# A change to a kernel

A Trainium2 kernel in Tile for eight cores. Each change is traced through the code before it is run; then its result is given, and at the end why.

## The inputs

From the reference program:

~~~python
kernel_name = 'mk_recurrent_d2_jaxref_r4_41cfc6'
~~~

The reference program's inputs, by name, type and shape, before any split over the cores:

~~~text
L0_attn_x: bfloat16 [4, 1024, 256]
L0_attn_qkv_w: bfloat16 [256, 768]
L0_attn_qkv_b: bfloat16 [768]
L0_attn_proj_w: bfloat16 [256, 256]
L0_attn_proj_b: bfloat16 [256]
L0_attn_rel_bias: bfloat16 [127, 16]
L0_ffn_w_router: bfloat16 [256, 32]
L0_ffn_w_gate: bfloat16 [32, 256, 256]
L0_ffn_w_up: bfloat16 [32, 256, 256]
L0_ffn_w_down: bfloat16 [32, 256, 256]
L1_attn_Wq: bfloat16 [256, 256]
L1_attn_bq: bfloat16 [256]
L1_attn_Wk: bfloat16 [256, 256]
L1_attn_bk: bfloat16 [256]
L1_attn_Wv: bfloat16 [256, 256]
L1_attn_bv: bfloat16 [256]
L1_ffn_Wg: bfloat16 [256, 8]
L1_ffn_bg: bfloat16 [8]
L1_ffn_W1: bfloat16 [8, 256, 1024]
L1_ffn_b1: bfloat16 [8, 1024]
L1_ffn_W2: bfloat16 [8, 1024, 256]
L1_ffn_b2: bfloat16 [8, 256]
~~~

## The kernel

This version passes the check below.

~~~python
import numpy as np
import ml_dtypes
import concourse.bass as bass
import concourse.tile as tile
from concourse import mybir
F32 = mybir.dt.float32
BF = mybir.dt.bfloat16
U32 = mybir.dt.uint32
AF = mybir.ActivationFunctionType
OP = mybir.AluOpType
AX = mybir.AxisListType
GROUPS = [list(range(8))]
NB = 129
def input_shard_spec():
    ax = ("core_a", "core_b", "hbm")
    return {
        "L0_attn_x": (("core_a", "core_b"), "hbm", None),
        "L0_ffn_w_gate": (ax, None, None),
        "L0_ffn_w_up": (ax, None, None),
        "L0_ffn_w_down": (ax, None, None),
    }
def _consts():
    bf = ml_dtypes.bfloat16
    p = np.arange(128)
    ident = np.eye(128)
    ustrict = (p[:, None] < p[None, :]).astype(np.float64)
    uincl = (p[:, None] <= p[None, :]).astype(np.float64)
    nlow = -(p[:, None] >= p[None, :]).astype(np.float64)
    ones = np.ones((128, 128))
    seg = np.tile((np.arange(128) % 32 != 0)[None, :], (128, 1))
    iorow = np.repeat(np.arange(128)[None, :], 128, 0)
    ca = np.concatenate([ident, ones, iorow], 1).astype(bf)
    cb = np.concatenate([ustrict, uincl, nlow, seg], 1).astype(bf)
    bins = np.array(list(range(1, 128)) + [0, 128])
    e = np.arange(256)
    ang = 2 * np.pi * np.outer(e, bins) / 256
    Fr, Fi = np.cos(ang), -np.sin(ang)
    Fi[:, 127:] = 0
    Fm = np.concatenate([Fr, Fi], 1)
    fwd = Fm.reshape(2, 128, 258).transpose(1, 0, 2)
    wgt = np.where((bins == 0) | (bins == 128), 1.0, 2.0) / 256
    Ir = (np.cos(ang) * wgt).T
    Ii = (-np.sin(ang) * wgt).T[:127]
    inv = np.concatenate([Ir, Ii], 0).reshape(2, 128, 256).transpose(1, 0, 2)
    cf = np.concatenate([fwd.reshape(128, -1), inv.reshape(128, -1)], 1).astype(bf)
    ex = np.arange(32)
    core, e4 = ex // 4, ex % 4
    iota32 = np.tile(1.0 * ex, (128, 1))
    B1 = np.tile(1024.0 * e4 + 128 * core, (128, 1))
    B2 = np.tile(4096.0 + 32 * e4 - 128 - 1024 * e4, (128, 1))
    coef = np.tile(128.0 - 32 * np.arange(4), (128, 1))
    col = np.tile(np.arange(32.0), (128, 1))
    pp = p[:, None].astype(np.float64)
    mh = np.tile(np.array([-0.5] * 4 + [0.5, -1.0, 0, 0]), (128, 1))
    hmask = np.zeros((128, 8))
    for h in range(8):
        hmask[16 * h : 16 * h + 16, h] = 1
    cs = np.concatenate([iota32, B1, B2, coef, col, pp, mh, hmask], 1).astype(np.float32)
    pc = np.zeros((8, 128, 24), np.float32)
    for r in range(8):
        pc[r, :, 0:4] = 4 * r + np.arange(4)
        pc[r, :, 4:12] = np.arange(8) < r
        pc[r, :, 12:20] = (np.arange(8) == r - 1) * (r % 2)
    hsel = np.zeros((16, 16, 64))
    for h in range(16):
        hsel[h, h] = 1
    hsel = hsel.reshape(16, 1024).astype(bf)
    return ca, cb, cf, cs, pc, hsel
class _InOrder:
    def __init__(self, tc, engine):
        self._tc, self._engine = tc, engine
    def __getattr__(self, name):
        fn = getattr(self._engine, name)
        return lambda *a, **k: self._tc.keep_in_program_order(fn(*a, **k))
def kernel(tc, ins, outs):
    nc = tc.nc
    V, S, G, PE = (_InOrder(tc, e) for e in (nc.vector, nc.scalar, nc.gpsimd, nc.tensor))
    SP = nc.sync
    out = outs[0]
    ca_np, cb_np, cf_np, cs_np, pc_np, hsel_np = _consts()
    ca_d = nc.inline_tensor(ca_np, name="ca")
    cb_d = nc.inline_tensor(cb_np, name="cb")
    cf_d = nc.inline_tensor(cf_np, name="cf")
    cs_d = nc.inline_tensor(cs_np, name="cs")
    pc_d = nc.inline_tensor(pc_np, name="pc")
    hsel_d = nc.inline_tensor(hsel_np, name="hsel")
    y_all = nc.dram_tensor("y_all", [5, 8, 128, 256], BF)
    x_all = nc.dram_tensor("x_all", [128, 8, 1024], BF)
    with (
        tc.sbuf_pool(name="sb", bufs=1) as sb,
        tc.sbuf_pool(name="wk", bufs=2) as wk,
        tc.psum_pool(name="pg", bufs=4) as pg,
        tc.psum_pool(name="pb", bufs=2) as pb,
    ):
        def T(name, shape, dt=F32, tag=None):
            return sb.tile(shape, dt, name=name, tag=tag or name)
        def P1(shape=(128, 512), dt=F32):
            return pg.tile(list(shape), dt, name="pg1", tag="pg1")
        def P2(shape=(128, 1024), dt=F32):
            return pb.tile(list(shape), dt, name="pb1", tag="pb1")
        def AG(dst, src, pattern, stream, sizes=None):
            with tc.collective(replica_groups=GROUPS, shared_outs=[dst], sems=1, stream=stream) as cc:
                (recv,) = cc.sems
                inc = cc.remote_dma_broadcast_einops(dst, src, remote_sem=recv, repeat=pattern)
                cc.wait_inc(recv, inc, acquire=[dst])
        x_sb = T("x_sb", [128, 4, 256], BF)
        wr = T("wr", [128, 2, 32], BF)
        ca = T("ca", [128, 384], BF)
        cb = T("cb", [128, 512], BF)
        cs = T("cs", [128, cs_np.shape[1]])
        pc = T("pc", [128, 24])
        xin = ins["L0_attn_x"][:, :, :].rearrange("b (c p) d -> p (b c) d", p=128)
        SP.dma_start(out=x_sb[:], in_=xin)
        nc.scalar.dma_start(out=ca[:], in_=ca_d[:, :])
        SP.dma_start(out=wr[:], in_=ins["L0_ffn_w_router"][:, :].rearrange("(k p) e -> p k e", p=128))
        nc.scalar.dma_start(out=cs[:], in_=cs_d[:, :])
        wqkv = T("wqkv", [128, 2, 768], BF)
        nc.scalar.dma_start(out=wqkv[:], in_=ins["L0_attn_qkv_w"][:, :].rearrange("(k p) e -> p k e", p=128))
        bq6 = T("bq6", [6, 128], BF)
        pid = SP.partition_id()
        SP.dma_start(out=pc[:], in_=pc_d[bass.ds(pid, 1), :, :].rearrange("o p k -> p (o k)"))
        SP.dma_start(out=cb[:], in_=cb_d[:, :])
        SP.dma_start(out=bq6[:], in_=ins["L0_attn_qkv_b"][:].rearrange("(m p) -> m p", p=128))
        relT = T("relT", [64, 64, 16], BF)
        rb = ins["L0_attn_rel_bias"][:, :]
        SP.dma_start(out=relT[:].rearrange("q j h -> q (j h)"), in_=bass.AP(rb.tensor, rb.offset, [[16, 64], [1, 1024]]))
        hsel = T("hsel", [16, 1024], BF)
        SP.dma_start(out=hsel[:], in_=hsel_d[:, :])
        def hold(inst, after, why):
            tc.add_manual_dep(
                inst.ins, after.ins.name, mybir.DependencyInfo(mybir.DependencyClass.Sync, mybir.DependencyReason.DATA), reason=why
            )
        wg = T("wg", [128, 4, 2, 256], BF)
        wu = T("wu", [128, 4, 2, 256], BF)
        wd = T("wd", [128, 4, 2, 256], BF)
        wp = T("wp", [128, 2, 256], BF)
        bp = T("bp", [1, 256], BF)
        cf = T("cf", [128, cf_np.shape[1]], BF)
        fwd = cf[:, 0:516].rearrange("p (k n) -> p k n", k=2)
        inv = cf[:, 516:1028].rearrange("p (k n) -> p k n", k=2)
        whr = T("whr", [128, 3, 2, 256], BF)
        bhr = T("bhr", [3, 256], BF)
        wg1 = T("wg1", [128, 2, 8], BF)
        bg1 = T("bg1", [1, 8], BF)
        b1r = T("b1r", [64, 128], BF)
        b2r = T("b2r", [8, 256], BF)
        W1 = T("W1", [128, 8, 2, 1024], BF)
        W2 = T("W2", [128, 8, 8, 256], BF)
        def load_l0(after):
            for t, n in ((wg, "gate"), (wu, "up"), (wd, "down")):
                i = SP.dma_start(out=t[:].rearrange("p e k f -> p (e k) f"), in_=ins["L0_ffn_w_" + n][:, :, :].rearrange("e (k p) f -> p (e k) f", p=128))
                hold(i, after, "behind the routing exchange")
            i = SP.dma_start(out=wp[:], in_=ins["L0_attn_proj_w"][:, :].rearrange("(k p) e -> p k e", p=128))
            hold(i, after, "behind the routing exchange")
            i = SP.dma_start(out=bp[:], in_=ins["L0_attn_proj_b"][:].unsqueeze(0))
            hold(i, after, "behind the routing exchange")
        def load_l1(after):
            chain = [after, after]
            def ld(o, i):
                d = SP.dma_start(out=o, in_=i)
                hold(d, chain[-2], "two loads in flight")
                chain.append(d)
            ld(cf[:], cf_d[:, :])
            for i, n in enumerate("qkv"):
                ld(whr[:, i], ins["L1_attn_W" + n][:, :].rearrange("(k p) d -> p k d", p=128))
                ld(bhr[i : i + 1, :], ins["L1_attn_b" + n][:].unsqueeze(0))
            ld(wg1[:], ins["L1_ffn_Wg"][:, :].rearrange("(k p) e -> p k e", p=128))
            ld(bg1[:], ins["L1_ffn_bg"][:].unsqueeze(0))
            ld(b1r[:], ins["L1_ffn_b1"][:, :].rearrange("e (t p) -> (e t) p", p=128))
            ld(b2r[:], ins["L1_ffn_b2"][:, :])
            for e in range(8):
                ld(W1[:, e], ins["L1_ffn_W1"][e].rearrange("(k p) f -> p k f", p=128))
                ld(W2[:, e], ins["L1_ffn_W2"][e].rearrange("(t p) d -> p t d", p=128))
        ident, ones, iorow = ca[:, 0:128], ca[:, 128:256], ca[:, 256:384]
        ustr, uinc, nlow, seg = (cb[:, 128 * i : 128 * i + 128] for i in range(4))
        iota32, B1, B2 = cs[:, 0:32], cs[:, 32:64], cs[:, 64:96]
        coef, colv, pv = cs[:, 96:100], cs[:, 100:132], cs[:, 132:133]
        mh, hmask = cs[:, 133:141], cs[:, 141:149]
        myexp, prior, carsel = pc[:, 0:4], pc[:, 4:12], pc[:, 12:20]
        mm, tp = PE.matmul, PE.transpose
        vB = T("vB", [128, 8, 8, 2, 17], BF)
        G.memset(vB[:], 0.0)
        for h2 in range(2):
            G.memset(vB[64 * h2 : 64 * h2 + 64, :, :, h2, 16], 1.0)
        exc = T("exc", [128, 5, 32], BF)
        G.memset(exc[:, 0, :], 0.0)
        bias = T("bias", [64, 16, 64], BF)
        G.tensor_copy(out=bias[:], in_=relT[:, ::-1, :].rearrange("q j h -> q h j"))
        i2 = T("i2", [64, 2, 64], BF)
        for w in range(2):
            G.tensor_copy(out=i2[:, w, :], in_=ident[0:64, 0:64])
        def transpose_all(src, nm, tag=None):
            dst = T(nm, [128, 2, 512], BF, tag=tag)
            for k in range(2):
                pt = P1((128, 1024), BF)
                for c in range(4):
                    tp(out=pt[:, c * 128 : c * 128 + 128], in_=src[:, c, k * 128 : k * 128 + 128], identity=ident)
                (S.copy if k else V.tensor_copy)(out=dst[:, k, :], in_=pt[:, 0:512])
            return dst
        one512 = T("one512", [1, 512], BF)
        V.memset(one512[:], 1.0)
        warm = T("warm", [1, 1])
        S.activation(out=warm[:], in_=one512[:, 0:1], func=AF.Sqrt)
        swp = P1()
        for k in range(2):
            mm(swp[:, 0:32], ones, wr[:, k, :], start=(k == 0), stop=(k == 1))
        ast = T("ast", [128, 4, 6])
        mv1 = T("mv1", [128, 4, 2])
        rs1 = T("rs1", [128, 4])
        for c in range(2):
            V.bn_stats(out=ast[:, c, :], in_=x_sb[:, c, :])
        wcn = T("wcn", [128, 2, 32])
        whl = T("whl", [128, 2, 2, 32], BF)
        for k in range(2):
            V.scalar_tensor_tensor(out=wcn[:, k], in0=swp[:, 0:32], scalar=-1.0 / 256, in1=wr[:, k], op0=OP.mult, op1=OP.add)
        V.tensor_copy(out=whl[:, :, 0, :], in_=wcn[:])
        V.tensor_tensor(out=whl[:, :, 1, :], in0=wcn[:], in1=whl[:, :, 0, :], op=OP.subtract)
        xT = T("xT", [128, 2, 512], BF)
        for k in range(2):
            pt = P1((128, 1024), BF)
            for c in range(4):
                tp(out=pt[:, c * 128 : c * 128 + 128], in_=x_sb[:, c, k * 128 : k * 128 + 128], identity=ident)
            (V.tensor_copy if k == 0 else S.copy)(out=xT[:, k, :], in_=pt[:, 0:512])
        for c in range(2, 4):
            V.bn_stats(out=ast[:, c, :], in_=x_sb[:, c, :])
        for c in range(4):
            V.bn_aggr(out=mv1[:, c, :], in_=ast[:, c, :])
        V.tensor_scalar(rs1[:], mv1[:, :, 1], 1e-5, None, OP.add)
        lgp = P1()
        lg = lgp[:, 0:128].rearrange("p (c e) -> p c e", c=4)
        for c in range(4):
            for k in range(2):
                for a in range(2):
                    mm(lg[:, c, :], xT[:, k, c * 128 : c * 128 + 128], whl[:, k, a, :], start=(k + a == 0), stop=(k + a == 2))
        mx8 = T("mx8", [128, 4, 8])
        ix8 = T("ix8", [128, 4, 8], U32)
        for c in range(4):
            V.max(out=mx8[:, c, :], in_=lg[:, c, :])
        for c in range(4):
            V.max_index(out=ix8[:, c, :], in_max=mx8[:, c, :], in_values=lg[:, c, :])
        pay = T("pay", [128, 4])
        V.tensor_copy(out=pay[:], in_=ix8[:, :, 0])
        ev = T("ev", [128, 8, 4])
        with tc.collective(replica_groups=GROUPS, shared_outs=[ev[:]], sems=1, stream="idx") as cc:
            (recv,) = cc.sems
            inc = cc.remote_dma_broadcast_einops(ev[:], pay[:], remote_sem=recv, repeat="R p f -> S p R f")
            S.activation(out=rs1[:], in_=rs1[:], func=AF.Sqrt)
            V.reciprocal(out=rs1[:], in_=rs1[:])
            xn = T("xn", [128, 4, 256], BF)
            for c in range(4):
                xn_last = V.tensor_scalar(xn[:, c, :], x_sb[:, c, :], mv1[:, c, 0:1], rs1[:, c : c + 1], OP.subtract, OP.mult)
            load_l0(xn_last)
            iox = T("iox", [128, 128, 32], BF)
            for q in range(4):
                S.copy(out=iox[:, :, 8 * q : 8 * q + 8], in_=iorow.unsqueeze(2).to_broadcast([128, 128, 8]))
            B432 = [128, 4, 32]
            oh = T("oh", B432, BF)
            tmp = T("tmp432", B432)
            V.tensor_tensor(
                out=oh[:], in0=iota32.unsqueeze(1).to_broadcast(B432), in1=pay[:].unsqueeze(2).to_broadcast(B432), op=OP.is_equal
            )
            for c in range(4):
                G.tensor_tensor(out=exc[:, c + 1, :], in0=exc[:, c, :], in1=oh[:, c, :], op=OP.add)
            cc.wait_inc(recv, inc, acquire=[ev[:]])
        with tc.collective(replica_groups=GROUPS, shared_outs=[x_all[:, :, :]], sems=1, stream="xall") as cc:
            (recv,) = cc.sems
            inc = cc.remote_dma_broadcast_einops(x_all[:, :, :], xn[:].rearrange("p c d -> p (c d)"), remote_sem=recv, repeat="R p f -> S p R f")
            bcol = T("bcol", [128, 6])
            pt = P1((128, 1024), BF)
            tp(out=pt[:, 0:6], in_=bq6[:], identity=ident[0:6, 0:6])
            V.tensor_scalar(bcol[:, 0:2], pt[:, 0:2], 0.25, None, OP.mult)
            V.tensor_copy(out=bcol[:, 2:6], in_=pt[:, 2:6])
            bvc = T("bvc", [128, 2], BF)
            V.tensor_copy(out=bvc[:], in_=pt[:, 4:6])
            xnT = transpose_all(xn, "xnT")
            qT = T("qT", [128, 2, 512], BF)
            kT = T("kT", [128, 2, 512], BF)
            kM = T("kM", [128, 2, 8, 8, 64], BF)
            def qk(m, o):
                pp_ = P1()
                cc_ = slice(o + m * 128, o + m * 128 + 128)
                for k in range(2):
                    mm(pp_[:], wqkv[:, k, cc_], xnT[:, k, :], start=(k == 0), stop=(k == 1))
                if o == 0:
                    S.activation(out=qT[:, m, :], in_=pp_[:], func=AF.Identity, scale=0.25, bias=bcol[:, m : m + 1])
                else:
                    S.activation(out=kT[:, m, :], in_=pp_[:], func=AF.Identity, bias=bcol[:, 2 + m : 3 + m])
            def kmask(engine, m, hs):
                ks = kT[:, m, :].rearrange("p (w k) -> p w k", w=8)
                for h in hs:
                    if engine is S:
                        S.activation(out=kM[:, m, :, h, :], in_=ks, func=AF.Copy, scale=hmask[:, h : h + 1])
                    else:
                        engine.tensor_scalar(kM[:, m, :, h, :], ks, hmask[:, h : h + 1], None, OP.mult)
            qk(0, 256)
            E3 = [128, 4, 32]
            evf = ev[:].rearrange("p r c -> p (r c)")
            MB = T("MB", [128, 2, 4, 32], BF)
            M = T("M", E3, BF)
            V.tensor_tensor(
                out=M[:], in0=evf.unsqueeze(1).to_broadcast(E3), in1=myexp.unsqueeze(2).to_broadcast(E3), op=OP.is_equal
            )
            Mf = M[:].rearrange("p e j -> p (e j)")
            sc = T("sc", [128, 128], BF)
            V.tensor_tensor_scan(out=sc[:], data0=seg, data1=Mf, initial=0.0, op0=OP.mult, op1=OP.add)
            posg = P1()
            mm(posg[:, 0:128], nlow, Mf, start=True, stop=False)
            mm(posg[:, 0:128], ones, sc[:], start=False, stop=True)
            pg3 = posg[:, 0:128].rearrange("p (e j) -> p e j", e=4)
            V.scalar_tensor_tensor(out=MB[:, 0], in0=pg3, scalar=160.0, in1=M[:], op0=OP.is_lt, op1=OP.mult)
            V.scalar_tensor_tensor(out=MB[:, 1], in0=pg3, scalar=128.0, in1=MB[:, 0], op0=OP.is_ge, op1=OP.mult)
            R2 = T("R2", E3)
            V.tensor_tensor(out=R2[:], in0=pg3, in1=MB[:, 0], op=OP.mult)
            R1 = T("R1", E3)
            V.tensor_tensor(out=R1[:], in0=MB[:, 1], in1=coef.unsqueeze(2).to_broadcast(E3), op=OP.mult)
            V.tensor_tensor(out=R2[:], in0=R2[:], in1=R1[:], op=OP.subtract)
            row = T("row", [128, 32], BF)
            with nc.allow_low_precision("rows below 128 are exact in bf16"):
                V.tensor_reduce(out=row[:], in_=R2[:].rearrange("p e j -> p j e"), axis=AX.X, op=OP.add)
            RH = T("RH", [128, 2, 2, 4, 32], BF)
            MB8 = MB[:].rearrange("p a e j -> p (a e) j")
            G.tensor_tensor(
                out=RH[:, 0].rearrange("p a e j -> p (a e) j"), in0=MB8, in1=colv.unsqueeze(1).to_broadcast([128, 8, 32]), op=OP.mult
            )
            G.tensor_scalar(RH[:, 1].rearrange("p a e j -> p (a e) j"), MB8, pv, None, OP.mult)
            OHs = T("OHs", [128, 128, 32], BF)
            for q in range(4):
                js = slice(8 * q, 8 * q + 8)
                V.tensor_tensor(
                    out=OHs[:, :, js], in0=iox[:, :, js], in1=row[:, js].unsqueeze(1).to_broadcast([128, 128, 8]), op=OP.is_equal
                )
            qk(0, 0)
            qk(1, 256)
            qk(1, 0)
            posp = P1()
            mm(posp[:, 0:160], ones, exc[:].rearrange("p c e -> p (c e)"), start=True, stop=False)
            mm(posp[:, 0:128], ustr, oh[:].rearrange("p c e -> p (c e)"), start=False, stop=True)
            pay2 = T("pay2", [128, 32])
            S.copy(out=pay2[:], in_=posp[:, 128:160])
            lposp = T("lposp", B432)
            S.copy(out=lposp[:], in_=posp[:, 0:128].rearrange("p (c e) -> p c e", c=4))
            kmask(V, 0, (0, 1, 2))
            kmask(S, 0, (3, 4, 5, 6))
            kmask(G, 0, (7,))
            idp = P1()
            for j in range(32):
                mm(
                    idp[:, 0:16],
                    OHs[:, :, j],
                    RH[:].rearrange("p h a e j -> p (h a e) j")[:, :, j],
                    start=(j == 0),
                    stop=(j == 31),
                )
            lo_ = T("lo_", [128, 8])
            V.tensor_scalar(lo_[:], idp[:, 8:16], 32.0, None, OP.mult)
            idl = T("idl", [128, 8])
            V.tensor_tensor(out=idl[:], in0=idp[:, 0:8], in1=lo_[:], op=OP.add)
            idx = T("idx", [128, 5], U32)
            ids = T("ids", [128, 1])
            V.tensor_reduce(out=ids[:], in_=idl[:, 4:8], axis=AX.X, op=OP.add)
            V.tensor_copy(out=idx[:, 4:5], in_=ids[:])
            V.tensor_tensor(out=idx[:, 0:4], in0=idl[:, 0:4], in1=idl[:, 4:8], op=OP.subtract)
            kmask(V, 1, (0, 1, 2, 3))
            kmask(G, 1, (4,))
            kmask(S, 1, (5, 6, 7))
            cc.wait_inc(recv, inc, acquire=[x_all[:, :, :]])
        xg = T("xg", [128, 5, 256], BF)
        xrows = x_all[:, :, :].rearrange("p r (c d) -> (p r c) d", c=4)
        for t in (4, 0, 1, 2, 3):
            gat = G.indirect_dma_start(
                out=xg[:, t, :], out_offset=None, in_=xrows, in_offset=bass.IndirectOffsetOnAxis(ap=idx[:, t : t + 1], axis=0)
            )
        load_l1(gat)
        ecnt = T("ecnt", [128, 8, 32])
        AG(ecnt[:], pay2[:], "R p f -> S p R f", "cnt")
        wv4 = wqkv[:, :, 512:768].rearrange("p k (a b d) -> p k b a d", a=8, b=2)
        def v_proj(wq):
            pp_ = P1()
            for w in range(4):
                ww = 4 * wq + w
                for h2 in range(2):
                    o_ = pp_[64 * h2 : 64 * h2 + 64, w * 128 : w * 128 + 128]
                    for k in range(2):
                        mm(o_, xnT[:, k, 64 * ww : 64 * ww + 64], wv4[:, k, h2], start=(k == 0), stop=(k == 1))
            for h2 in range(2):
                ps = slice(64 * h2, 64 * h2 + 64)
                S.copy(out=vB[ps, 4 * wq : 4 * wq + 4, :, h2, 0:16], in_=pp_[ps, :].rearrange("p (w a d) -> p w a d", w=4, a=8))
        bpp = T("bpp", [1, 256], BF)
        sO = T("sO", [128, 4, 256], BF)
        aoT = T("aoT", [128, 2, 512], BF)
        aob = T("aob", [128, 4, 256], BF)
        at = {}
        def a_scores(pr):
            sp = P2()
            at[pr] = {"sp": sp}
            for m in range(2):
                sl = sp[:, 512 * m : 512 * m + 512]
                for w2 in range(2):
                    w = 2 * pr + w2
                    mm(
                        sl[64 * w2 : 64 * w2 + 64, :],
                        qT[:, m, 64 * w : 64 * w + 64],
                        kM[:, m, w].rearrange("p h k -> p (h k)"),
                        start=True,
                        stop=False,
                    )
                mm(sl, i2[:].rearrange("p a b -> p (a b)"), bias[:, 8 * m : 8 * m + 8, :].rearrange("p h k -> p (h k)"), start=False, stop=True)
            smx = wk.tile([128, 16], BF, name="smx", tag="smx")
            with nc.allow_low_precision("softmax is invariant to the shift; bf16 max"):
                V.tensor_reduce(out=smx[:], in_=sp[:].rearrange("p (h k) -> p h k", h=16), axis=AX.X, op=OP.max, negate=True)
            at[pr]["smx"] = smx
        def a_exp(pr):
            sp, smx = at[pr]["sp"], at[pr]["smx"]
            ptm = P1((128, 1024), BF)
            tp(out=ptm[0:16, 0:128], in_=smx[:], identity=ident)
            mT = wk.tile([16, 128], BF, name="mT", tag="mT")
            V.tensor_copy(out=mT[:], in_=ptm[0:16, 0:128])
            for m in range(2):
                mm(sp[:, 512 * m : 512 * m + 512], mT[:], hsel[:, 512 * m : 512 * m + 512], start=False, stop=True, skip_group_check=True)
            pe_ = wk.tile([128, 1024], BF, name="pe_", tag="pe_")
            S.activation(out=pe_[:], in_=sp[:], func=AF.Exp)
            at[pr]["pe"] = pe_
        def a_tr(pr):
            pe_ = at[pr]["pe"]
            pt = P1((128, 1024), BF)
            for hp in range(8):
                tp(out=pt[:, hp * 128 : hp * 128 + 128], in_=pe_[:, hp * 128 : hp * 128 + 128], identity=ident)
            pT = wk.tile([128, 1024], BF, name="pT", tag="pT")
            V.tensor_copy(out=pT[:], in_=pt[:])
            at[pr]["pT"] = pT
        def a_av(pr):
            pT = at[pr]["pT"]
            op_ = P1()
            for w2 in range(2):
                w = 2 * pr + w2
                for hp in range(8):
                    mm(
                        op_[64 * w2 : 64 * w2 + 64, hp * 34 : hp * 34 + 34],
                        pT[:, hp * 128 + 64 * w2 : hp * 128 + 64 * w2 + 64],
                        vB[:, w, hp].rearrange("p a b -> p (a b)"),
                        start=True,
                        stop=True,
                    )
            o3 = op_[:, 0:272].rearrange("p (h d) -> p h d", h=16)
            rc = wk.tile([128, 16], F32, name="rc", tag="rc")
            V.reciprocal(out=rc[:], in_=o3[:, :, 16])
            V.tensor_tensor(
                out=aob[:, pr, :].rearrange("p (h d) -> p h d", h=16),
                in0=o3[:, :, 0:16],
                in1=rc[:].unsqueeze(2).to_broadcast([128, 16, 16]),
                op=OP.mult,
            )
        def a_proj(pr):
            pt2 = P1((128, 1024), BF)
            for k in range(2):
                tp(out=pt2[:, k * 128 : k * 128 + 128], in_=aob[:, pr, k * 128 : k * 128 + 128], identity=ident)
            S.copy(out=aoT[:, :, pr * 128 : pr * 128 + 128], in_=pt2[:, 0:256].rearrange("p (k n) -> p k n", k=2))
            pp_ = P1()
            for k in range(2):
                mm(pp_[:, 0:256], aoT[:, k, pr * 128 : pr * 128 + 128], wp[:, k, :], start=(k == 0), stop=False)
            mm(pp_[:, 0:256], one512[:, 0:128], bpp[:], start=False, stop=True)
            S.mul(out=sO[:, pr, :], in_=pp_[:, 0:256], mul=0.5)
        xgT = T("xgT", [128, 2, 4, 160], BF)
        y_sb = T("y_sb", [128, 5, 256], BF)
        hx = T("hx", [128, 4, 2, 160], BF)
        def x_tr(t):
            pt = P1((128, 1024), BF)
            for k in range(2):
                tp(out=pt[:, k * 128 : k * 128 + 128], in_=xg[:, t, k * 128 : k * 128 + 128], identity=ident)
            if t == 4:
                V.tensor_copy(out=xgT[:, :, :, 128:160], in_=pt[:, 0:256].rearrange("p (k e n) -> p k e n", k=2, e=4))
            else:
                V.tensor_copy(out=xgT[:, :, t, 0:128], in_=pt[:, 0:256].rearrange("p (k n) -> p k n", k=2))
        def f_up(e):
            gu2 = P2()
            gp, up = gu2[:, 0:512], gu2[:, 512:1024]
            for w, pp_ in ((wg, gp), (wu, up)):
                for f in range(2):
                    for k in range(2):
                        mm(pp_[:, f * 160 : f * 160 + 160], w[:, e, k, f * 128 : f * 128 + 128], xgT[:, k, e, :], start=(k == 0), stop=(k == 1))
            th = wk.tile([128, 320], F32, name="th", tag="th")
            S.activation(out=th[:], in_=gp[:, 0:320], func=AF.Tanh, scale=0.5)
            gu = wk.tile([128, 320], F32, name="gu", tag="gu")
            V.scalar_tensor_tensor(out=gu[:], in0=th[:], scalar=1.0, in1=gp[:, 0:320], op0=OP.add, op1=OP.mult)
            V.scalar_tensor_tensor(
                out=hx[:, e].rearrange("p f n -> p (f n)"), in0=gu[:], scalar=0.5, in1=up[:, 0:320], op0=OP.mult, op1=OP.mult
            )
        def f_down(e):
            yp = P1()
            for f in range(2):
                mm(yp[:, 0:256], hx[:, e, f, 0:128], wd[:, e, f, :], start=(f == 0), stop=(f == 1))
            S.copy(out=y_sb[:, e, :], in_=yp[:, 0:256])
        lpos = T("lpos", [128, 4])
        V.tensor_tensor(out=tmp[:], in0=oh[:], in1=lposp[:], op=OP.mult)
        V.tensor_reduce(out=lpos[:], in_=tmp[:], axis=AX.X, op=OP.add)
        b1s = T("b1s", [128, 4])
        b2s = T("b2s", [128, 4])
        for dst, Bx in ((b1s, B1), (b2s, B2)):
            V.tensor_tensor(out=tmp[:], in0=oh[:], in1=Bx.unsqueeze(1).to_broadcast(B432), op=OP.mult)
            V.tensor_reduce(out=dst[:], in_=tmp[:], axis=AX.X, op=OP.add)
        lm = T("lm", B432)
        V.tensor_tensor(out=lm[:], in0=lg, in1=mx8[:, :, 0:1].to_broadcast(B432), op=OP.subtract)
        zs = T("zs", [128, 4])
        for c in range(4):
            S.activation(out=lm[:, c, :], in_=lm[:, c, :], func=AF.Exp, scale=rs1[:, c : c + 1], accum_out=zs[:, c : c + 1])
        gate = T("gate", [128, 4])
        a_scores(0)
        a_scores(1)
        x_tr(4)
        a_exp(0)
        x_tr(0)
        f_up(0)
        v_proj(0)
        x_tr(1)
        f_up(1)
        f_down(0)
        v_proj(1)
        x_tr(2)
        f_up(2)
        f_down(1)
        a_exp(1)
        a_tr(0)
        x_tr(3)
        f_up(3)
        f_down(2)
        a_av(0)
        f_down(3)
        yo = P1()
        for e in range(4):
            for f in range(2):
                mm(yo[32 * e : 32 * e + 32, 0:256], hx[:, e, f, 128:160], wd[:, e, f, :], start=(f == 0), stop=(f == 1))
        S.copy(out=y_sb[:, 4, :], in_=yo[:, 0:256])
        ydst = [y_all[t, :, :, :] for t in range(5)]
        with tc.collective(replica_groups=GROUPS, shared_outs=ydst, sems=1, stream="y") as cc:
            (recv,) = cc.sems
            inc = 0
            for t in range(5):
                inc += cc.remote_dma_broadcast_einops(ydst[t], y_sb[:, t, :], remote_sem=recv, repeat="R p f -> S R p f")
            V.reciprocal(out=gate[:], in_=zs[:])
            pbm = T("pbm", [128, 32, 8])
            V.tensor_tensor(
                out=pbm[:], in0=ecnt[:].rearrange("p r e -> p e r"), in1=prior.unsqueeze(1).to_broadcast([128, 32, 8]), op=OP.mult
            )
            pbase = T("pbase", [128, 32])
            V.tensor_reduce(out=pbase[:], in_=pbm[:], axis=AX.X, op=OP.add)
            V.tensor_tensor(out=tmp[:], in0=oh[:], in1=pbase[:].unsqueeze(1).to_broadcast(B432), op=OP.mult)
            gpos = T("gpos", [128, 4])
            V.tensor_reduce(out=gpos[:], in_=tmp[:], axis=AX.X, op=OP.add)
            V.tensor_tensor(out=gpos[:], in0=gpos[:], in1=lpos[:], op=OP.add)
            ge = T("ge", [128, 4])
            V.scalar_tensor_tensor(out=ge[:], in0=gpos[:], scalar=160.0, in1=gate[:], op0=OP.is_lt, op1=OP.mult)
            V.tensor_scalar(gpos[:], gpos[:], 159.0, None, OP.min)
            hr = T("hr", [128, 4])
            V.scalar_tensor_tensor(out=hr[:], in0=gpos[:], scalar=128.0, in1=b2s[:], op0=OP.is_ge, op1=OP.mult)
            V.tensor_tensor(out=b1s[:], in0=gpos[:], in1=b1s[:], op=OP.add)
            hidx = T("hidx", [128, 4], U32)
            V.tensor_tensor(out=hidx[:], in0=hr[:], in1=b1s[:], op=OP.add)
            pp_ = P1()
            for k in range(2):
                mm(pp_[0:1, 0:256], bvc[:, k : k + 1], wp[:, k, :], start=(k == 0), stop=(k == 1))
            V.tensor_tensor(out=bpp[:], in0=pp_[0:1, 0:256], in1=bp[:], op=OP.add)
            a_scores(2)
            a_tr(1)
            a_scores(3)
            a_av(1)
            a_exp(2)
            a_proj(0)
            a_exp(3)
            a_tr(2)
            a_proj(1)
            a_av(2)
            a_tr(3)
            a_av(3)
            a_proj(2)
            a_proj(3)
            cc.wait_inc(recv, inc, acquire=ydst)
        yt = T("yt", [128, 4, 256], BF, tag="relT")
        yrows = y_all[:, :, :, :].rearrange("t r p d -> (t r p) d")
        for c in range(4):
            G.indirect_dma_start(
                out=yt[:, c, :], out_offset=None, in_=yrows, in_offset=bass.IndirectOffsetOnAxis(ap=hidx[:, c : c + 1], axis=0)
            )
        WF = T("WF", [128, 3, 2, 258], BF)
        bF = T("bF", [1, 3, 258], BF)
        bhT = T("bhT", [128, 2, 3], BF)
        def wfreq(i):
            for m in range(2):
                pp_ = P1()
                for k in range(2):
                    mm(pp_[:, 0:258], whr[:, i, k, m * 128 : m * 128 + 128], fwd[:, k, :], start=(k == 0), stop=(k == 1))
                S.copy(out=WF[:, i, m, :], in_=pp_[:, 0:258])
            pp_ = P1()
            for k in range(2):
                mm(pp_[0:1, 0:258], bhT[:, k, i : i + 1], fwd[:, k, :], start=(k == 0), stop=(k == 1))
            S.copy(out=bF[:, i, :], in_=pp_[0:1, 0:258])
        x2 = T("x2", [128, 4, 256], tag="wg")
        xn2 = T("xn2", [128, 4, 256], BF, tag="qT")
        x2T = T("x2T", [128, 2, 512], BF, tag="kT")
        bst = T("bst", [128, 4, 6])
        mv2 = T("mv2", [128, 4, 2])
        rs2 = T("rs2", [128, 4])
        nb2 = T("nb2", [128, 4])
        def x2_a(c):
            r = wk.tile([128, 256], F32, name="r", tag="r")
            V.scalar_tensor_tensor(out=r[:], in0=yt[:, c, :], scalar=ge[:, c : c + 1], in1=xn[:, c, :], op0=OP.mult, op1=OP.add)
            th2 = wk.tile([128, 256], F32, name="th2", tag="th2")
            S.activation(out=th2[:], in_=r[:], func=AF.Tanh, scale=0.5)
            rr[c] = (r, th2)
        def x2_b(c):
            r, th2 = rr[c]
            V.scalar_tensor_tensor(out=r[:], in0=th2[:], scalar=1.0, in1=r[:], op0=OP.add, op1=OP.mult)
            V.tensor_tensor(out=r[:], in0=r[:], in1=sO[:, c, :], op=OP.mult)
            V.tensor_tensor(out=x2[:, c, :], in0=r[:], in1=x_sb[:, c, :], op=OP.add)
            V.bn_stats(out=bst[:, c, :], in_=x2[:, c, :])
            V.bn_aggr(out=mv2[:, c, :], in_=bst[:, c, :])
            cc_ = slice(c, c + 1)
            G.tensor_scalar(rs2[:, cc_], mv2[:, cc_, 1], 1e-5, None, OP.add)
            G.tensor_tensor(out=rs2[:, cc_], in0=rs2[:, cc_], in1=mh[:, 0:1], op=OP.pow)
            G.tensor_scalar(nb2[:, cc_], mv2[:, cc_, 0], rs2[:, cc_], -1.0, OP.mult, OP.mult)
        def x2_c(c):
            cc_ = slice(c, c + 1)
            S.activation(out=xn2[:, c, :], in_=x2[:, c, :], func=AF.Identity, scale=rs2[:, cc_], bias=nb2[:, cc_])
            pt = P1((128, 1024), BF)
            for k in range(2):
                tp(out=pt[:, k * 128 : k * 128 + 128], in_=xn2[:, c, k * 128 : k * 128 + 128], identity=ident)
            V.tensor_copy(out=x2T[:, :, c * 128 : c * 128 + 128], in_=pt[:, 0:256].rearrange("p (k n) -> p k n", k=2))
        rr = {}
        pt = P1((128, 1024), BF)
        for k in range(2):
            tp(out=pt[:, 4 * k : 4 * k + 3], in_=bhr[:, k * 128 : k * 128 + 128], identity=ident[0:3, 0:3])
        S.copy(out=bhT[:], in_=pt[:, 0:8].rearrange("p (k n) -> p k n", k=2)[:, :, 0:3])
        b1T = T("b1T", [128, 64])
        pt = P1((128, 1024), BF)
        tp(out=pt[:, 0:64], in_=b1r[:], identity=ident[0:64, 0:64])
        S.copy(out=b1T[:], in_=pt[:, 0:64])
        for i in range(3):
            wfreq(i)
        x2_a(0)
        x2_a(1)
        x2_b(0)
        x2_a(2)
        x2_b(1)
        x2_c(0)
        x2_a(3)
        x2_b(2)
        x2_c(1)
        x2_b(3)
        x2_c(2)
        x2_c(3)
        glp = P1()
        gl = glp[:, 0:32].rearrange("p (c e) -> p c e", c=4)
        for c in range(4):
            for k in range(2):
                mm(gl[:, c, :], x2T[:, k, c * 128 : c * 128 + 128], wg1[:, k, :], start=(k == 0), stop=False)
            mm(gl[:, c, :], one512[:, 0:128], bg1[:], start=False, stop=True)
        B48 = [128, 4, 8]
        l1 = T("l1", B48)
        V.tensor_copy(out=l1[:], in_=gl)
        m8 = T("m8", B48)
        i8 = T("i8", B48, U32)
        for c in range(4):
            V.max(out=m8[:, c, :], in_=l1[:, c, :])
        for c in range(4):
            V.max_index(out=i8[:, c, :], in_max=m8[:, c, :], in_values=l1[:, c, :])
        pe1 = T("pe1", B48)
        V.tensor_tensor(out=pe1[:], in0=m8[:], in1=m8[:, :, 0:1].to_broadcast(B48), op=OP.subtract)
        S.activation(out=pe1[:], in_=pe1[:], func=AF.Exp)
        z1 = T("z1", [128, 4])
        V.tensor_reduce(out=z1[:], in_=pe1[:], axis=AX.X, op=OP.add)
        if2 = T("if2", [128, 4, 2])
        V.tensor_copy(out=if2[:], in_=i8[:, :, 0:2])
        den = T("den", [128, 4])
        V.tensor_scalar(den[:], pe1[:, :, 1], 1.0, None, OP.add)
        V.scalar_tensor_tensor(out=den[:], in0=z1[:], scalar=1e-8, in1=den[:], op0=OP.mult, op1=OP.add)
        V.reciprocal(out=den[:], in_=den[:])
        w12 = T("w12", [128, 4, 2])
        V.tensor_tensor(out=w12[:], in0=pe1[:, :, 0:2], in1=den[:].unsqueeze(2).to_broadcast([128, 4, 2]), op=OP.mult)
        cw = T("cw", B48)
        ok = [T("ok0", B48), T("ok1", B48)]
        for k in range(2):
            V.tensor_tensor(
                out=ok[k][:],
                in0=iota32[:, 0:8].unsqueeze(1).to_broadcast(B48),
                in1=if2[:, :, k : k + 1].to_broadcast(B48),
                op=OP.is_equal,
            )
            V.tensor_tensor(out=ok[k][:], in0=ok[k][:], in1=w12[:, :, k : k + 1].to_broadcast(B48), op=OP.mult)
        V.tensor_tensor(out=cw[:], in0=ok[0][:], in1=ok[1][:], op=OP.add)
        cwb = T("cwb", B48, BF)
        V.tensor_copy(out=cwb[:], in_=cw[:])
        cwT = T("cwT", [8, 512], BF)
        acc = T("acc", [128, 4, 256], tag="wu")
        def second_bias():
            pt = P1((128, 1024), BF)
            for c in range(4):
                tp(out=pt[0:8, c * 128 : c * 128 + 128], in_=cwb[:, c, :], identity=ident)
            V.tensor_copy(out=cwT[:], in_=pt[0:8, 0:512])
            for c in range(4):
                pp_ = P1()
                mm(pp_[:, 0:256], cwT[:, c * 128 : c * 128 + 128], b2r[:], start=True, stop=True)
                V.tensor_copy(out=acc[:, c, :], in_=pp_[:, 0:256])
        f = T("f", [128, 4, 3, 2, NB], BF, tag="vB")
        hr_ = T("hr_", [128, 4, 5, NB], tag="kM")
        mag, raw = hr_[:, :, 0:3, :], hr_[:, :, 3:5, :]
        xk = T("xk", [128, 4, 2, NB], BF, tag="aob")
        s1 = T("s1", [128, 4, 256], BF, tag="wd")
        def cmul(dst, a, b, conj):
            ta = wk.tile([128, 2, NB], F32, name="ta", tag="th")
            tb = wk.tile([128, 2, NB], F32, name="tb", tag="gu")
            V.tensor_tensor(out=ta[:], in0=a, in1=b, op=OP.mult)
            V.tensor_tensor(out=tb[:, 0, :], in0=a[:, 0, :], in1=b[:, 1, :], op=OP.mult)
            V.tensor_tensor(out=tb[:, 1, :], in0=a[:, 1, :], in1=b[:, 0, :], op=OP.mult)
            V.tensor_tensor(out=dst[:, 0, :], in0=ta[:, 0, :], in1=ta[:, 1, :], op=OP.add if conj else OP.subtract)
            V.tensor_tensor(out=dst[:, 1, :], in0=tb[:, 1, :], in1=tb[:, 0, :], op=OP.subtract if conj else OP.add)
        xk2 = lambda c: xk[:, c].rearrange("p a n -> p (a n)")
        def freq(c, i):
            pp_ = P1()
            for k in range(2):
                mm(pp_[:, 0:258], x2T[:, k, c * 128 : c * 128 + 128], WF[:, i, k, :], start=(k == 0), stop=False)
            mm(pp_[:, 0:258], one512[:, 0:128], bF[:, i, :], start=False, stop=True)
            S.copy(out=f[:, c, i].rearrange("p a n -> p (a n)"), in_=pp_[:, 0:258])
            if i == 2:
                sq = wk.tile([128, 3, 2, NB], F32, name="sq", tag="pe_")
                V.tensor_tensor(out=sq[:], in0=f[:, c], in1=f[:, c], op=OP.mult)
                V.tensor_tensor(out=mag[:, c], in0=sq[:, :, 0, :], in1=sq[:, :, 1, :], op=OP.add)
                cmul(raw[:, c], f[:, c, 1], f[:, c, 2], False)
        def units():
            mflat = mag[:].rearrange("p c b n -> p c (b n)")
            S.activation(out=mflat, in_=mflat, func=AF.Sqrt)
            V.tensor_scalar(mflat, mflat, 1e-8, None, OP.add)
            V.tensor_tensor(out=mag[:, :, 1, :], in0=mag[:, :, 1, :], in1=mag[:, :, 2, :], op=OP.mult)
            V.reciprocal(out=mag[:, :, 1, :], in_=mag[:, :, 1, :])
            for c in range(4):
                V.tensor_tensor(out=xk[:, c], in0=raw[:, c], in1=mag[:, c, 1, :].unsqueeze(1).to_broadcast([128, 2, NB]), op=OP.mult)
        def units_q():
            V.reciprocal(out=mag[:, :, 0, :], in_=mag[:, :, 0, :])
        tall = T("tall", [128, 8, 2])
        cd = T("cd", [128, 2, 2, 128], BF)
        def carry():
            totp = P1()
            for b in range(2):
                for c in range(4):
                    mm(totp[:, b : b + 1], xk2(c)[:, 128 * b : 128 * b + 128], ones[:, 0:1], start=(c == 0), stop=(c == 3))
            tot = T("tot", [128, 2])
            V.tensor_copy(out=tot[:], in_=totp[:, 0:2])
            AG(tall[:], tot[:], "R p f -> S p R f", "car")
            cm = T("cm", [128, 8, 2])
            G.tensor_tensor(out=cm[:], in0=tall[:], in1=carsel.unsqueeze(2).to_broadcast([128, 8, 2]), op=OP.mult)
            car = T("car", [128, 2])
            V.tensor_reduce(out=car[:], in_=cm[:].rearrange("p r b -> p b r"), axis=AX.X, op=OP.add)
            carh = T("carh", [128, 2], BF)
            carl = T("carl", [128, 2])
            V.tensor_copy(out=carh[:], in_=car[:])
            carf = T("carf", [128, 2])
            V.tensor_copy(out=carf[:], in_=carh[:])
            V.tensor_tensor(out=carl[:], in0=car[:], in1=carf[:], op=OP.subtract)
            for b in range(2):
                G.tensor_scalar(cd[:, b, 0, :], ident, carf[:, b : b + 1], None, OP.mult)
                G.tensor_scalar(cd[:, b, 1, :], ident, carl[:, b : b + 1], None, OP.mult)
        ob = {}
        def unbind_a(c):
            cp = P1()
            mm(cp[:, 0:258], uinc, xk2(c), start=True, stop=False)
            for c2 in range(c):
                mm(cp[:, 0:258], ones, xk2(c2), start=False, stop=False)
            for b in range(2):
                for a in range(2):
                    mm(cp[:, 128 * b : 128 * b + 128], ones, cd[:, b, a, :], start=False, stop=(a == 1 and b == 1))
            o_ = wk.tile([128, 2, NB], BF, name="o_", tag="o_")
            oc = wk.tile([128, 2, NB], F32, name="oc", tag="r")
            cmul(oc[:], cp[:, 0:258].rearrange("p (a n) -> p a n", a=2), f[:, c, 0], True)
            V.tensor_tensor(out=o_[:], in0=oc[:], in1=mag[:, c, 0, :].unsqueeze(1).to_broadcast([128, 2, NB]), op=OP.mult)
            ob[c] = o_
        def unbind_b(c):
            of = ob[c][:].rearrange("p a n -> p (a n)")
            pt2 = P1((128, 1024), BF)
            for k in range(2):
                tp(out=pt2[:, k * 128 : k * 128 + 128], in_=of[:, k * 128 : k * 128 + 128], identity=ident)
            oT = wk.tile([128, 2, 128], BF, name="oT", tag="oT")
            V.tensor_copy(out=oT[:], in_=pt2[:, 0:256].rearrange("p (k n) -> p k n", k=2))
            ob[c] = oT
        def unbind_c(c):
            oT = ob[c]
            pp_ = P1()
            for k in range(2):
                mm(pp_[:, 0:256], oT[:, k, :], inv[:, k, :], start=(k == 0), stop=(k == 1))
            V.tensor_scalar(s1[:, c, :], pp_[:, 0:256], 0.5, None, OP.mult)
        fill = {}
        for n in range(12):
            fill[(n // 4, 2 * (n % 4) + 1)] = [lambda n=n: freq(n // 3, n % 3)]
        fill[(1, 2)] = [second_bias]
        fill[(3, 0)] = [units]
        fill[(4, 7)] = [carry, units_q]
        for c in range(4):
            fill.setdefault((5 + c // 3, (3 * c) % 9), []).append(lambda c=c: unbind_a(c))
            fill.setdefault((5 + (3 * c + 5) // 8, (3 * c + 5) % 8), []).append(lambda c=c: unbind_b(c))
            fill.setdefault((5 + (3 * c + 7) // 8, (3 * c + 7) % 8), []).append(lambda c=c: unbind_c(c))
        hTs = {}
        yps = {}
        def up(e, ft):
            if ft == 0:
                hTs[e] = T("hT", [128, 8, 512], BF, tag=("iox", "OHs")[e % 2])
            pp_ = P1()
            for k in range(2):
                mm(pp_[:], W1[:, e, k, ft * 128 : ft * 128 + 128], x2T[:, k, :], start=(k == 0), stop=(k == 1))
            S.activation(out=hTs[e][:, ft, :], in_=pp_[:], func=AF.Gelu_apprx_tanh, bias=b1T[:, e * 8 + ft : e * 8 + ft + 1])
        def comb(e, c, yp):
            V.scalar_tensor_tensor(out=acc[:, c, :], in0=yp, scalar=cw[:, c, e : e + 1], in1=acc[:, c, :], op0=OP.mult, op1=OP.add)
        def down(e, g):
            c, half = g // 2, g % 2
            if e == 7:
                if half == 0:
                    yps[e] = P1()
                yp = yps[e][:, 0:256]
            else:
                if g % 4 == 0:
                    yps[e] = pb.tile([128, 512], F32, name="yp", tag="pb1")
                yp = yps[e][:, (c % 2) * 256 : (c % 2) * 256 + 256]
            for ft in range(4 * half, 4 * half + 4):
                mm(yp, hTs[e][:, ft, c * 128 : c * 128 + 128], W2[:, e, ft, :], start=(ft == 0), stop=(ft == 7))
            if half and (e == 7):
                comb(e, c, yp)
                finish(c)
            elif half and c % 2:
                comb(e, c - 1, yps[e][:, 0:256])
                comb(e, c, yp)
        fin = T("fin", [128, 4, 256], BF, tag="xT")
        def finish(c):
            th3 = wk.tile([128, 256], F32, name="th2", tag="th2")
            S.activation(out=th3[:], in_=acc[:, c, :], func=AF.Tanh, scale=0.5)
            r = wk.tile([128, 256], F32, name="r3", tag="r")
            V.scalar_tensor_tensor(out=r[:], in0=th3[:], scalar=1.0, in1=acc[:, c, :], op0=OP.add, op1=OP.mult)
            V.tensor_tensor(out=r[:], in0=r[:], in1=s1[:, c, :], op=OP.mult)
            V.tensor_tensor(out=fin[:, c, :], in0=r[:], in1=x2[:, c, :], op=OP.add)
        for e in range(-1, 8):
            for g in range(8):
                if e == 2:
                    if g == 0:
                        for g2 in range(8):
                            up(e + 1, g2)
                elif e < 7:
                    up(e + 1, g)
                if e >= 0:
                    down(e, g)
                for fn in fill.pop((e + 1, g), []):
                    fn()
        assert not fill, fill
        oall = T("oall", [128, 4, 8, 256], BF, tag="kM")
        o4 = out[:, :, :].rearrange("b s d -> (b s) d").rearrange("(r c p) d -> c p r d", r=8, p=128)
        odst = [oall[:, c] for c in range(4)]
        with tc.collective(replica_groups=GROUPS, shared_outs=odst, sems=4, stream="out") as cc:
            incs = []
            for c in range(4):
                incs.append(cc.remote_dma_broadcast_einops(odst[c], fin[:, c, :], remote_sem=cc.sems[c], repeat="R p f -> S p R f"))
            for c in range(4):
                cc.wait_inc(cc.sems[c], incs[c], acquire=[odst[c]])
        for c in range(4):
            SP.dma_start(out=o4[c], in_=oall[:, c])
~~~

## The check

Each version is built for the chip and then run in the instruction-level simulator with its race detector on. The run must end, and the outputs must be finite and agree with the reference within bounds. A version can fail by a data race, a semaphore race, a deadlock, NaN or inf, wrong values, a read of memory that it has not written, or a refusal by the build. The simulator fills memory that was never written with NaN and refuses most reads of bytes that still belong to an earlier tile. Tile gives a tile its slot at its first write; tiles of one tag take their slots in the order in which the code first writes them, while other ready work may be reordered; a deadlock over slots is found when the kernel is built. The race detector takes semaphore waits and drains, with what follows from them, as order. Queue order serves between TensorE's matmuls and transposes, except in the row-tile case below; on another engine it does not order a compute instruction's write after an earlier compute instruction's read, whatever the distance. It also counts as data races, when nothing orders them, two engines on one PSUM bank and 32-partition quadrant, reads included; two matmuls from different row tiles of one tiling mode into one bank and quadrant; and two Pool instructions in which different Q7 cores both read or both write the same 16 partitions, the cores being counted from each operand's start partition. A wait on an engine's compute instruction covers its earlier compute instructions. Most reads of SBUF or PSUM bytes last written under another tensor's name are refused, padding included.

## Change 1, to the kernel above

~~~diff
--- before.py
+++ after.py
@@ -146,20 +146,22 @@
         b2r = T("b2r", [8, 256], BF)
         W1 = T("W1", [128, 8, 2, 1024], BF)
         W2 = T("W2", [128, 8, 8, 256], BF)
-        def load_l0(after):
-            for t, n in ((wg, "gate"), (wu, "up"), (wd, "down")):
-                i = SP.dma_start(out=t[:].rearrange("p e k f -> p (e k) f"), in_=ins["L0_ffn_w_" + n][:, :, :].rearrange("e (k p) f -> p (e k) f", p=128))
+        def load_l0(after, which):
+            for t, n in which:
+                if n in ("gate", "up", "down"):
+                    i = SP.dma_start(out=t[:].rearrange("p e k f -> p (e k) f"), in_=ins["L0_ffn_w_" + n][:, :, :].rearrange("e (k p) f -> p (e k) f", p=128))
+                elif n == "w":
+                    i = SP.dma_start(out=t[:], in_=ins["L0_attn_proj_w"][:, :].rearrange("(k p) e -> p k e", p=128))
+                else:
+                    i = SP.dma_start(out=t[:], in_=ins["L0_attn_proj_b"][:].unsqueeze(0))
                 hold(i, after, "behind the routing exchange")
-            i = SP.dma_start(out=wp[:], in_=ins["L0_attn_proj_w"][:, :].rearrange("(k p) e -> p k e", p=128))
-            hold(i, after, "behind the routing exchange")
-            i = SP.dma_start(out=bp[:], in_=ins["L0_attn_proj_b"][:].unsqueeze(0))
-            hold(i, after, "behind the routing exchange")
+        def load_one(chain, o, i):
+            d = SP.dma_start(out=o, in_=i)
+            hold(d, chain[-2], "two loads in flight")
+            chain.append(d)
         def load_l1(after):
             chain = [after, after]
-            def ld(o, i):
-                d = SP.dma_start(out=o, in_=i)
-                hold(d, chain[-2], "two loads in flight")
-                chain.append(d)
+            ld = lambda o, i: load_one(chain, o, i)
             ld(cf[:], cf_d[:, :])
             for i, n in enumerate("qkv"):
                 ld(whr[:, i], ins["L1_attn_W" + n][:, :].rearrange("(k p) d -> p k d", p=128))
@@ -168,6 +170,9 @@
             ld(bg1[:], ins["L1_ffn_bg"][:].unsqueeze(0))
             ld(b1r[:], ins["L1_ffn_b1"][:, :].rearrange("e (t p) -> (e t) p", p=128))
             ld(b2r[:], ins["L1_ffn_b2"][:, :])
+        def load_w(after):
+            chain = [after, after]
+            ld = lambda o, i: load_one(chain, o, i)
             for e in range(8):
                 ld(W1[:, e], ins["L1_ffn_W1"][e].rearrange("(k p) f -> p k f", p=128))
                 ld(W2[:, e], ins["L1_ffn_W2"][e].rearrange("(t p) d -> p t d", p=128))
@@ -249,10 +254,11 @@
             xn = T("xn", [128, 4, 256], BF)
             for c in range(4):
                 xn_last = V.tensor_scalar(xn[:, c, :], x_sb[:, c, :], mv1[:, c, 0:1], rs1[:, c : c + 1], OP.subtract, OP.mult)
-            load_l0(xn_last)
+            load_l0(xn_last, ((wg, "gate"), (wu, "up")))
             iox = T("iox", [128, 128, 32], BF)
             for q in range(4):
                 S.copy(out=iox[:, :, 8 * q : 8 * q + 8], in_=iorow.unsqueeze(2).to_broadcast([128, 128, 8]))
+            S.activation(out=warm[:], in_=one512[:, 0:1], func=AF.Exp)
             B432 = [128, 4, 32]
             oh = T("oh", B432, BF)
             tmp = T("tmp432", B432)
@@ -366,12 +372,15 @@
             cc.wait_inc(recv, inc, acquire=[x_all[:, :, :]])
         xg = T("xg", [128, 5, 256], BF)
         xrows = x_all[:, :, :].rearrange("p r (c d) -> (p r c) d", c=4)
+        gats = []
         for t in (4, 0, 1, 2, 3):
             gat = G.indirect_dma_start(
                 out=xg[:, t, :], out_offset=None, in_=xrows, in_offset=bass.IndirectOffsetOnAxis(ap=idx[:, t : t + 1], axis=0)
             )
-        load_l1(gat)
+            gats.append(gat)
+        load_l0(gats[0], ((wd, "down"), (wp, "w"), (bp, "b")))
         ecnt = T("ecnt", [128, 8, 32])
+        load_l1(gats[4])
         AG(ecnt[:], pay2[:], "R p f -> S p R f", "cnt")
         wv4 = wqkv[:, :, 512:768].rearrange("p k (a b d) -> p k b a d", a=8, b=2)
         def v_proj(wq):
@@ -498,44 +507,50 @@
         for dst, Bx in ((b1s, B1), (b2s, B2)):
             V.tensor_tensor(out=tmp[:], in0=oh[:], in1=Bx.unsqueeze(1).to_broadcast(B432), op=OP.mult)
             V.tensor_reduce(out=dst[:], in_=tmp[:], axis=AX.X, op=OP.add)
-        lm = T("lm", B432)
-        V.tensor_tensor(out=lm[:], in0=lg, in1=mx8[:, :, 0:1].to_broadcast(B432), op=OP.subtract)
-        zs = T("zs", [128, 4])
-        for c in range(4):
-            S.activation(out=lm[:, c, :], in_=lm[:, c, :], func=AF.Exp, scale=rs1[:, c : c + 1], accum_out=zs[:, c : c + 1])
-        gate = T("gate", [128, 4])
         a_scores(0)
+        v_proj(0)
         a_scores(1)
         x_tr(4)
-        a_exp(0)
         x_tr(0)
         f_up(0)
-        v_proj(0)
+        v_proj(1)
+        a_exp(0)
         x_tr(1)
         f_up(1)
         f_down(0)
-        v_proj(1)
+        a_tr(0)
+        a_exp(1)
         x_tr(2)
         f_up(2)
         f_down(1)
-        a_exp(1)
-        a_tr(0)
+        a_scores(2)
         x_tr(3)
         f_up(3)
         f_down(2)
         a_av(0)
+        a_tr(1)
         f_down(3)
         yo = P1()
         for e in range(4):
             for f in range(2):
                 mm(yo[32 * e : 32 * e + 32, 0:256], hx[:, e, f, 128:160], wd[:, e, f, :], start=(f == 0), stop=(f == 1))
-        S.copy(out=y_sb[:, 4, :], in_=yo[:, 0:256])
+        ylast = S.copy(out=y_sb[:, 4, :], in_=yo[:, 0:256])
+        load_w(ylast)
         ydst = [y_all[t, :, :, :] for t in range(5)]
         with tc.collective(replica_groups=GROUPS, shared_outs=ydst, sems=1, stream="y") as cc:
             (recv,) = cc.sems
             inc = 0
             for t in range(5):
                 inc += cc.remote_dma_broadcast_einops(ydst[t], y_sb[:, t, :], remote_sem=recv, repeat="R p f -> S R p f")
+            a_scores(3)
+            a_exp(2)
+            a_av(1)
+            lm = T("lm", B432)
+            V.tensor_tensor(out=lm[:], in0=lg, in1=mx8[:, :, 0:1].to_broadcast(B432), op=OP.subtract)
+            zs = T("zs", [128, 4])
+            for c in range(4):
+                S.activation(out=lm[:, c, :], in_=lm[:, c, :], func=AF.Exp, scale=rs1[:, c : c + 1], accum_out=zs[:, c : c + 1])
+            gate = T("gate", [128, 4])
             V.reciprocal(out=gate[:], in_=zs[:])
             pbm = T("pbm", [128, 32, 8])
             V.tensor_tensor(
@@ -559,19 +574,14 @@
             for k in range(2):
                 mm(pp_[0:1, 0:256], bvc[:, k : k + 1], wp[:, k, :], start=(k == 0), stop=(k == 1))
             V.tensor_tensor(out=bpp[:], in0=pp_[0:1, 0:256], in1=bp[:], op=OP.add)
-            a_scores(2)
-            a_tr(1)
-            a_scores(3)
-            a_av(1)
-            a_exp(2)
             a_proj(0)
+            a_tr(2)
             a_exp(3)
-            a_tr(2)
             a_proj(1)
             a_av(2)
             a_tr(3)
+            a_proj(2)
             a_av(3)
-            a_proj(2)
             a_proj(3)
             cc.wait_inc(recv, inc, acquire=ydst)
         yt = T("yt", [128, 4, 256], BF, tag="relT")
~~~

### Trace

1. The hunks in order, without judgement.
 - `load_l0(after, which)`, `load_one(chain, o, i)`: the SP weight loads are split. The buffers are the same (`wg wu wd wp bp`).
 - `load_w(after)`: the sixteen `W1`/`W2` loads get their own chain.
 - `load_l0(xn_last, ((wg, "gate"), (wu, "up")))`, plus a new `S.activation(out=warm[:], in_=one512[:, 0:1], func=AF.Exp)` after the `iox` copies.
 - `gats` collects the five gathers. `load_l0(gats[0], ...)` loads `wd, wp, bp`, and `load_l1(gats[4])` follows.
 - The `lm`/`zs` block moves from before `a_scores(0)` into the "y" collective. Its read of `lg` (a `pg1` PSUM tile) moves with it.
 - The attention and FFN call sequence is reordered, touching tags `pg1` (4 slots) and `pb1` (2 slots). `load_w(ylast)` is added.
 - Inside the "y" collective, `a_scores(3), a_exp(2), a_av(1)` come first; the tail is reordered.

2. Loader split. For `n == "gate"`, `"up"` and `"down"` the source is `ins["L0_ffn_w_" + n]`, as before. `"w"` gives `L0_attn_proj_w` and `"b"` gives `L0_attn_proj_b`, with the old rearrange and `unsqueeze`. Between the two calls all five buffers are written once. In `load_one`, `chain[-2]` on `[after, after]` gives `after` for the first two loads, then the load two back. `load_l1` makes 1 + 6 + 4 = 11 loads and `load_w` makes 16, so every former load is still issued. Every destination keeps its own name and tile.

3. Could a hold close a cycle? `wd, wp, bp` wait for `gats[0]`, a Pool gather that needs `idx` and `x_all`, neither of which depends on these loads. `load_l1` waits on `gats[4]`. `load_w` waits on `ylast`, the S copy into `y_sb[:, 4, :]`. That copy needs `wd`, whose load was issued earlier on SP, and the first use of `W1` is `up(0, 0)`, long after. The holds point backwards only, provided `ylast` itself can run.

4. The `warm` activation reads `one512[:, 0:1]`, a [1, 1] bf16 value set by `V.memset(one512[:], 1.0)`, and writes `warm`, already written by the Sqrt activation. These are SBUF operands on ScalarE with a legal function. Its S neighbours are the `iox` copy and the `pay2` path, and neither touches `warm`. Nothing is unwritten here.

5. Later read of `lg`. The tile `lgp` takes one of the four `pg1` slots until the moved `V.tensor_tensor(out=lm[:], in0=lg, ...)`. Could that starve `pg1`? In the kernel before the change, `lgp` already stays live across `pt`, two transposes, four `qk` tiles, `posg`, `posp` and `idp`. That is more than four later tiles, so slots come from a free pool and not from a fixed rotation. Three slots remain. Each `P1()` in `v_proj`, `x_tr`, `f_down`, `a_tr`, `a_av` and `yo` is emptied by its own function's copy. No `P1` tile waits for `lm`, so three slots suffice. `oh`, `rs1` and `mx8` are untouched in between, and `zs` is still written before `V.reciprocal(out=gate[:], in_=zs[:])`.

6. The reordered calls against tag `pb1`. `pb` is declared `tc.psum_pool(name="pb", bufs=2)`, and `P2` allocates `(128, 1024)` F32, which is 4096 bytes or two banks. Two slots are eight KiB, and the other four banks belong to `pg`. Users of `pb1` here are `a_scores` (`sp = P2()`) and `f_up` (`gu2 = P2()`).
 The lifetime of `sp` runs from the first matmul of `a_scores(pr)` to the last reader in `a_exp(pr)`: `mm(sp[:, 512 * m : ...], mT[:], hsel[...], start=False, ...)`, then `S.activation(out=pe_[:], in_=sp[:], func=AF.Exp)`.
 The lifetime of `gu2` lies inside `f_up(e)`, up to the second `scalar_tensor_tensor`, which reads `up`.

7. The old order by hand: `a_scores(0)` takes slot A; `a_scores(1)` takes B; `a_exp(0)` frees A; `f_up(0)`, `f_up(1)`, `f_up(2)` use A in turn; `a_exp(1)` frees B; `f_up(3)` follows. At most two tiles are live at once.

8. The new order by hand: `a_scores(0)` takes A. `v_proj(0)` uses only `pg1`. `a_scores(1)` takes B. `x_tr(4)` and `x_tr(0)` use only `pg1`. `f_up(0)` calls `P2()`, the third `pb1` tile, with A held by `sp0` and B by `sp1`. After it come `v_proj(1)` and only then `a_exp(0)`. `a_exp(1)` comes later still, after `a_tr(0)`.
 So the first write of `gu2`, `mm(pp_[:, f * 160 : ...], w[:, e, k, ...], xgT[:, k, e, :], ...)`, needs a slot that only the end of `a_exp(0)` or `a_exp(1)` can free.

9. Can the scheduler run `a_exp(0)` ahead of `f_up(0)`? `PE`, `S` and `V` are `_InOrder` wrappers, and every instruction passes through `self._tc.keep_in_program_order(...)`. On TensorE, the transpose of `smx` into `ptm` and the two `hsel` matmuls into `sp0` are issued by the code after the eight `f_up(0)` matmuls, so they keep behind them. On ScalarE, the Exp that reads `sp0` comes after the Tanh of `f_up(0)`. The cycle is then: the `gu2` matmul waits for the slot of `sp0`; that slot waits for Exp on `sp0`; Exp waits for the `hsel` matmul and the earlier Tanh; both wait for the `gu2` matmul. The same cycle goes through `sp1`.

10. Could the release come before `a_exp`? `at[pr] = {"sp": sp}` is the tile `a_exp` reads and accumulates into, so `a_exp` is an accessor and the slot stays taken until it completes. Could another tile be first in the tag? First writes go in code order: `sp0`, `sp1`, `gu2`. No earlier code uses `P2()`, and with `bufs=2` no third slot exists.

11. The remaining places, briefly. The later steps also tighten `pb1`: `a_scores(2)` precedes `f_up(3)`, by which point `a_exp(0)` and `a_exp(1)` are both past, so two live tiles would fit. `a_scores(3)` then `a_exp(2)` fit as well. `a_tr(0)` follows `a_exp(0)`, and `a_av(0)` follows `a_tr(0)` and both `v_proj` calls. `bpp` is written before `a_proj(0)`. The `wk` tags `smx`, `mT`, `pe_` and `pT` have two slots each; `smx` of `a_scores(2)` comes after `a_exp(0)`, so it can take a slot.

12. Weighing. The loader split, the Exp warm-up and the longer life of `lgp` close. The order `a_scores(0)`, `a_scores(1)`, `f_up(0)`, `a_exp(0)` asks for three live `pb1` tiles from two slots, with engine order pinned, so it holds on every schedule and is met while the kernel is being built. The forecast is a slot deadlock found by the build.

Verdict before the run: it deadlocks (chance of passing: 3 in 100).

### Result

The version deadlocked.

~~~text
concourse.bass_interp.DeadlockException: Deadlock detected!
Tile pb1_479 (needed by I-480, InstMatmult from kernel.py::74) is waiting for a slot of tag 'pb1' (without tag= or offset=, a tile's tag is its name) of pool 'pb' (bufs=2); all of that tag's slots are held by pb1_434, pb1_462.
If the tiles on a line above must be live at the same time, raise bufs= for their tag or give some of them another tag.
Core 0, ins I-481, InstMatmult from kernel.py::74 deadlocked waiting for instruction I-480, InstMatmult from kernel.py::74 to start in instruction I-481
Core 0, ins I-482, InstMatmult from kernel.py::74 deadlocked waiting for instruction I-481, InstMatmult from kernel.py::74 to start in instruction I-482
~~~

## Trying a fix

Steps 8 and 9 found this fault. By the order of first writes, pb1_434 and pb1_462 are the two score tiles and pb1_479 is `gu2` of `f_up(0)`, whose first matmul is I-480; I-481 and I-482 queue behind it. `a_exp(0)` must precede `f_up(0)`.

~~~diff
--- before.py
+++ after.py
@@ -513,7 +513,7 @@
         x_tr(4)
         x_tr(0)
+        a_exp(0)
         f_up(0)
         v_proj(1)
-        a_exp(0)
         x_tr(1)
         f_up(1)
~~~

`a_exp(0)` now frees the first score tile before `gu2` is written. After that, `f_up(0)` and `f_up(1)` share with `sp1`, and `f_up(3)` and `a_scores(3)` each meet only `sp2`, so `pb1` never needs three slots. The two-slot `wk` tags also close: every `pe_`, `pT` and `smx` has its last reader before the third write. The remaining risk is a fault elsewhere in the moved loads or in the longer life of `lgp`, which leaves three `pg1` slots. Chance of passing: 88 in 100.

The patched version passed the check.

The pass shows that no other fault in change 1 stops the check; the patched version was not run on a chip. The patch cures the fault. It gives up running `f_up(0)` and `v_proj(1)` ahead of `a_exp(0)`. "`a_exp(0)` must precede `f_up(0)`" is too strong: with `a_scores(1)` moved behind `f_up(0)`, two slots would also do there; no run tested that.

## Why change 1 failed

A slot of a tag comes free only after the last use of the tile in it. If that use is queued behind the first write of a tile that needs the slot, neither can run. The two slots come from `tc.psum_pool(name="pb", bufs=2)`, and the pinned order from `keep_in_program_order`. Before the change, `a_exp(0)` stood ahead of `f_up(0)`, so only the second score tile was live beside `gu2`.

On a chip. The build stops while the instructions are being ordered, so no program exists and nothing reaches a chip.

The trace in hindsight. Steps 8 to 10 decided it. Two steps have a false detail. Step 5 says that each `P1()` "is emptied by its own function's copy"; in `a_av` the tile `op_` is read by `V.reciprocal` and `V.tensor_tensor`, and `yo` belongs to no function. These reads also follow at once in the code and none waits for `lm`, so the step's conclusion stands. Step 4 says "Its S neighbours are the `iox` copy and the `pay2` path"; the next S instruction in the code is the `S.copy` into `xnT` in `transpose_all`, with the `qk` activations before `pay2`. That copy does not touch `warm` either, so the step's conclusion stands. The failing version got no further than the build, but the patched version keeps the loader split, the Exp warm-up and the longer-lived `lgp`, and its pass settles the doubts of steps 2 to 5 for the simulator.

To carry over. When calls that share a slot tag are reordered, count the tiles live between each first write and last reader in the new order, and compare with `bufs`; where engines are kept in program order, a release queued behind instructions that need the next tile can never come first.
